# A change to a kernel

A Trainium2 kernel in Tile for eight cores. Each change is traced through the code before it is run; then its result is given, and at the end why.

## The inputs

From the reference program:

~~~python
kernel_name = 'mk_prb_d1_jaxref_r4_88d2cc'
~~~

The reference program's inputs, by name, type and shape, before any split over the cores:

~~~text
L0_attn_x: bfloat16 [16, 512, 256]
L0_attn_Wq: bfloat16 [256, 256]
L0_attn_Wk: bfloat16 [256, 256]
L0_attn_Wv: bfloat16 [256, 256]
L0_attn_Wo: bfloat16 [256, 256]
L0_attn_qn_w: bfloat16 [16]
L0_attn_kn_w: bfloat16 [16]
L0_ffn_centroids: bfloat16 [8, 256]
L0_ffn_ln_g: bfloat16 [256]
L0_ffn_ln_b: bfloat16 [256]
L0_ffn_w1: bfloat16 [8, 256, 1024]
L0_ffn_b1: bfloat16 [8, 1024]
L0_ffn_w2: bfloat16 [8, 1024, 256]
L0_ffn_b2: bfloat16 [8, 256]
~~~

## The kernel

This version passes the check below. Parts that the changes do not touch are left out, as marked.

~~~python
import numpy as np
from statistics import NormalDist
import concourse.bass as bass
import concourse.tile as tile
from concourse import mybir
F32 = mybir.dt.float32
BF16 = mybir.dt.bfloat16
I32 = mybir.dt.int32
ALU = mybir.AluOpType
ACT = mybir.ActivationFunctionType
AX = mybir.AxisListType
GROUPS = [list(range(8))]
SH8 = ("core_a", "core_b", "hbm")
ZS = 33.0
ROUNDS = 3
NS = 24
HALFWIN = 16.0
def input_shard_spec():
    return {
        "L0_ffn_w1": (SH8, None, None),
        "L0_ffn_b1": (SH8, None),
        "L0_ffn_w2": (SH8, None, None),
        "L0_ffn_b2": (SH8, None),
    }
class Plan:
    def __init__(self, nc, t0):
        self.names = {id(nc.vector): "V", id(nc.scalar): "S", id(nc.gpsimd): "G", id(nc.tensor): "T", id(nc.sync): "D"}
        self.t = dict.fromkeys("VSGTD", t0)
        self.acc = {}
        self.pools = {}
        self.order = {}
        self.live = {}
        self.holder = {}
        self.done = set()
        self.lock = None
        self.table = None
    def can_alloc(self, tag):
        o, n = self.order.setdefault(tag, []), self.pools[tag][1]
        return len(o) < n or o[-n] not in self.live
    def alloc(self, tag, shape, dt, name):
        tile = self.pools[tag][0](shape, dt, name)
        o, n = self.order[tag], self.pools[tag][1]
        if len(o) >= n:
            self.acc[tile.tensor.name] = self.acc.get(o[-n], [])
        o.append(tile.tensor.name)
        self.live[tile.tensor.name] = tag
        return tile
    def free(self, tile):
        self.live.pop(tile.tensor.name)
        self.holder.pop(tile.tensor.name, None)
    @staticmethod
    def span(ap):
        off = ap.offset
        if not isinstance(off, int):
            return 0, 1 << 30
        dims = [tuple(d) for d in ap.ap]
        inner = dims[1:]
        if dims[0][0] > 0:
            off %= dims[0][0]
        return off, off + sum(abs(s) * (n - 1) for s, n in inner if isinstance(s, int)) + 1
# ... lines 61 to 74 left out
    def size(ap):
        n = 1
        for _, c in list(ap.ap)[1:]:
            n *= c
        return n
# ... lines 80 to 114 left out
    def ready(self, eng, acc):
        t = 0.0
        for name, lo, hi, wr, _ in acc:
            for l, h, end, e, w in self.acc.get(name, ()):
                if (w or wr) and l < hi and lo < h:
                    t = max(t, end + (0.0 if e == eng == "T" else 0.13 if e == eng else 0.22))
        return t
# ... lines 122 to 157 left out
    def now(self, gen, marks=None):
        reply = None
        while True:
            try:
                v = gen.send(reply)
            except StopIteration:
                return
            reply = None
            if v[0] == "op":
                v[1][0](*v[1][1], **v[1][2])
            elif v[0] == "call":
                v[1]()
            else:
                ok, reply = self.handle(v)
                assert ok, v
                if v[0] == "mark" and marks is not None:
                    marks -= 1
                    if marks == 0:
                        return
    def run(self, seqs):
        heads = {}
        reply = {}
        seqs = {n: (g, b) for n, g, b in seqs}
        while seqs:
# ... lines 182 to 224 left out
            if best is None:
                if not seqs:
                    return
                raise RuntimeError("no sequence can go on: " + str({n: heads[n][:2] for n in seqs}))
            _, n, eng, op, acc, rdy = best; print("HD", n, eng, round(max(self.t[eng],rdy),2), " ".join(f"{m}:{v[0] if v[0] != "op" else v[2]}{v[1][0] if v[0]=="alloc" else v[1] if v[0]=="wait" else round(max(self.t[v[2]],self.ready(v[2],v[3])),2) if v[0]=="op" else 0}" for m, v in heads.items()))
            if op[0] == "call":
                s = max(self.t[eng], rdy)
# ... lines 232 to 238 left out
def op(f, *a, **k):
    return "op", (f, a, k)
def call(f, eng, reads, writes, dur, lat):
    return "call", f, eng, reads, writes, dur, lat
MARK = ("mark",)
def wait(e):
    return "wait", e
def alloc(*a):
    return "alloc", a
def free(t):
    return "free", t
def kernel(tc, ins, outs):
    nc = tc.nc
    with nc.allow_non_contiguous_dma("small parameter loads"):
        _body(tc, nc, ins, outs)
def _body(tc, nc, ins, outs):
# ... lines 255 to 257 left out
    V, S, G, T = nc.vector, nc.scalar, nc.gpsimd, nc.tensor
# ... lines 259 to 271 left out
    def row(v):
        return np.broadcast_to(np.asarray(v, float).reshape(-1), (128, np.size(v)))
# ... lines 274 to 287 left out
    sc_all = nc.dram_tensor("sc_all", [8, 8, 1024], F32)
    h_all = nc.dram_tensor("h_all", [2, 8, 128, 1024], BF16)
    slot_d = nc.dram_tensor("slot_d", [8448, 1], I32)
    ktok_d = nc.dram_tensor("ktok_d", [8192, 8], F32)
    from contextlib import ExitStack
    with ExitStack() as es:
        P = es.enter_context(tc.sbuf_pool(name="P", bufs=1))
        W = es.enter_context(tc.sbuf_pool(name="W", bufs=2))
# ... lines 296 to 299 left out
        def ptile(shape, dt, name):
            return P.tile(shape, dt, name=name)
        def gps(shape, dt, name):
            return ps_g.tile(shape, dt, name=name, tag="g")
        def cps(shape, dt, name):
            return ps_c.tile(shape, dt, name=name, tag="c")
# ... lines 306 to 319 left out
        def C(n):
            return cst[:, offs[n][0]:offs[n][1]]
        wraw = {}
        for i, n in enumerate(["Wk", "Wq", "Wv", "Wo"]):
            wraw[n] = ptile([128, 2, 256], BF16, "raw" + n)
# ... lines 325 to 330 left out
        idb = ptile([128, 128], BF16, "idb")
        G.tensor_scalar(out=idb[:], in0=iod[:], scalar1=0.0, scalar2=None, op0=ALU.is_equal)
# ... lines 333 to 337 left out
        io256b = ptile([128, 256], BF16, "io256b")
        G.tensor_copy(out=io256b[:], in_=io256[:])
# ... lines 340 to 350 left out
        RE = {mybir.EngineType.PE, mybir.EngineType.DVE, mybir.EngineType.Activation}
        def stats(h):
            js = slice(h * 4, h * 4 + 4)
            for j in range(h * 4, h * 4 + 4):
                yield op(V.bn_stats, out=st[:, j, :], in_=xo[:, j, :])
            for j in range(h * 4, h * 4 + 4):
                yield op(V.bn_aggr, out=mv[:, j, :], in_=st[:, j, :])
        def r12(h):
            js = slice(h * 4, h * 4 + 4)
            yield op(S.activation, out=rr[:, 2, js], in_=mv[:, js, 1], func=ACT.Ln, scale=1.0 + 1e-5, bias=eps10[:])
            yield op(S.activation, out=rr[:, 1, js], in_=rr[:, 2, js], func=ACT.Exp, scale=-0.5)
        def xnorm(b):
            for j in range(b * 4, b * 4 + 4):
                yield op(V.tensor_scalar, out=xn[:, j, :], in0=xo[:, j, :], scalar1=mean[:, j:j + 1], scalar2=rr[:, 0, j:j + 1], op0=ALU.subtract, op1=ALU.mult)
        def r1(h):
            js = slice(h * 4, h * 4 + 4)
            yield op(S.activation, out=rr[:, 3, js], in_=mv[:, js, 1], func=ACT.Ln, bias=eps5[:])
            yield op(S.activation, out=rr[:, 0, js], in_=rr[:, 3, js], func=ACT.Exp, scale=-0.5)
        def aps_(shape, dt, name):
            return ps_s.tile(shape, dt, name=name, tag="sp")
        WT = {}
        def wtr(n):
            WT[n] = ptile([128, 2, 256], BF16, "T" + n)
            wps = yield alloc("g", [128, 2, 256], BF16, "wps")
            for a in range(2):
                for k in range(2):
                    yield op(T.transpose, wps[:, k, a * 128:(a + 1) * 128], wraw[n][:, a, k * 128:(k + 1) * 128], idb[:])
            yield op(V.tensor_copy, out=WT[n][:], in_=wps[:])
            yield free(wps)
# ... lines 380 to 386 left out
        R = {}
        def prologue(b):
            bs = slice(b * 512, b * 512 + 512)
            def evac(out, in_):
                if b == 0:
                    return op(S.activation, out=out, in_=in_, func=ACT.Copy)
                else:
                    return op(V.tensor_copy, out=out, in_=in_)
# ... lines 395 to 407 left out
            qk = W.tile([128, 4, 512], BF16, name="qk", bufs=1)
            sq = W.tile([128, 4, 512], BF16, name="sq", bufs=1)
            m = 2 if b == 0 else 1
            for ni, n in enumerate(["Wk", "Wq"]):
                for d0 in range(0, 2, m):
# ... lines 413 to 417 left out
                    for dt in range(d0, d0 + m):
                        for k in range(2):
                            yield op(T.matmul, qps[:, dt - d0, :], lhsT=WT[n][:, k, dt * 128:(dt + 1) * 128], rhs=xnT[:, b * 4:b * 4 + 4, k, :], start=(k == 0), stop=(k == 1))
                    yield evac(qk[:, i0:i0 + m, :], qps[:])
                    yield free(qps)
                if b == 0:
                    yield op(V.tensor_tensor, out=sq[:, ni * 2:ni * 2 + 2, :], in0=qk[:, ni * 2:ni * 2 + 2, :], in1=qk[:, ni * 2:ni * 2 + 2, :], op=ALU.mult)
                else:
                    yield op(G.tensor_tensor, out=sq[:, ni * 2:ni * 2 + 2, :], in0=qk[:, ni * 2:ni * 2 + 2, :], in1=qk[:, ni * 2:ni * 2 + 2, :], op=ALU.mult)
                yield MARK
            msp = yield alloc("g", [128, 512], F32, "msp")
            for i in range(4):
                yield op(T.matmul, msp[32 * i:32 * i + 32, :], lhsT=hsel[:], rhs=sq[:, i, :], start=True, stop=True)
            rl = W.tile([128, 512], F32, name="rl", bufs=1)
            yield op(S.activation, out=rl[:], in_=msp[:], func=ACT.Ln, bias=epsr[:])
            yield free(msp)
            rsq = W.tile([128, 512], BF16, name="rsq", bufs=1)
            yield op(S.activation, out=rsq[:], in_=rl[:], func=ACT.Exp, scale=-0.5)
            yield MARK
            kn = qk[:, 0:2, :]
            for ni in range(2):
                for d0 in range(0, 2, m):
                    i0 = ni * 2 + d0
                    if b == 0:
                        rp = yield alloc("s", [128, 2, 512], F32, "rp")
                    else:
                        rp = yield alloc("g", [128, 1, 512], F32, "rp")
                    for dt in range(d0, d0 + m):
                        i = ni * 2 + dt
                        yield op(T.matmul, rp[:, dt - d0, :], lhsT=hexp[32 * i:32 * i + 32, :], rhs=rsq[32 * i:32 * i + 32, :], start=True, stop=True)
                    if ni == 0:
                        yield op(V.tensor_tensor, out=qk[:, i0:i0 + m, :], in0=qk[:, i0:i0 + m, :], in1=rp[:], op=ALU.mult)
                    else:
                        yield op(V.tensor_tensor, out=qh[:, d0:d0 + m, bs], in0=qk[:, i0:i0 + m, :], in1=rp[:], op=ALU.mult)
                    yield free(rp)
                if ni == 0:
                    yield op(V.tensor_scalar, out=kh[:, :, 0, bs], in0=kn, scalar1=mq[:, 0:1], scalar2=None, op0=ALU.mult)
                yield MARK
            yield op(V.tensor_scalar, out=kh[:, :, 1, bs], in0=kn, scalar1=mq[:, 1:2], scalar2=None, op0=ALU.mult)
            plan.done.add(("qk", b))
        def values(b):
            yield wait(("xnT", b))
            for j in range(b * 4, b * 4 + 4, 2):
                vps = yield alloc("g", [128, 2, 256], F32, "vps")
                for i in range(2):
                    for k in range(2):
                        yield op(T.matmul, vps[:, i, :], lhsT=xnT[:, j + i, k, :], rhs=WT["Wv"][:, k, :], start=(k == 0), stop=(k == 1))
                yield op(V.tensor_copy, out=va[:, j:j + 2, :, 0:16], in_=vps[:].rearrange("p j (h d) -> p j h d", d=16))
                yield free(vps)
            plan.done.add(("v", b))
        ons = {}
        probs = {}
        def exponentials(units):
            for b, dt, pr in units:
                yield wait(("qk", b))
                for gg in range(2):
                    probs[b, dt, pr, gg] = []
                    for kt in range(4):
                        sp = yield alloc("s", [128, 2, 512], F32, "sp")
                        for g2 in range(2):
                            g = gg * 2 + g2
                            yield op(T.matmul, sp[:, g2, :], lhsT=kh[32 * g:32 * g + 32, dt, pr, b * 512 + kt * 128:b * 512 + (kt + 1) * 128], rhs=qh[32 * g:32 * g + 32, dt, b * 512:b * 512 + 512], start=True, stop=True)
                        pt = yield alloc("pt", [128, 2, 512], BF16, "pt")
                        yield op(S.activation, out=pt[:], in_=sp[:], func=ACT.Exp)
                        yield free(sp)
                        probs[b, dt, pr, gg].append(pt)
                    plan.done.add(("pt", b, dt, pr, gg))
        oall = ps_o.tile([128, 3, 4, 2, 17], F32, name="oall")
        def averages(units):
            n, done = 0, []
            for b, dt, pr in units:
                yield wait(("v", b))
                if b not in ons:
                    ons[b] = W.tile([128, 4, 256], BF16, name="on")
                for gg in range(2):
                    yield wait(("pt", b, dt, pr, gg))
                    pts = probs[b, dt, pr, gg]
                    if n >= 3:
                        yield wait(("n",) + done[n - 3])
                    done.append((b, dt, pr, gg))
                    oacc = oall[:, n % 3]
                    n += 1
                    for g2 in range(2):
                        hd = dt * 8 + 4 * gg + 2 * g2 + pr
                        for qt in range(4):
                            for kt in range(4):
                                yield op(T.matmul, oacc[:, qt, g2, :], lhsT=pts[kt][:, g2, qt * 128:(qt + 1) * 128], rhs=va[:, b * 4 + kt, hd, :], start=(kt == 0), stop=(kt == 3))
                    for pt in pts:
                        yield free(pt)
                    plan.done.add(("av", b, dt, pr, gg))
                    todo.append((oacc, b, dt, pr, gg))
        todo = []
        def normalize(units):
            for b, dt, pr in units:
                for gg in range(2):
                    yield wait(("av", b, dt, pr, gg))
                    oacc = todo.pop(0)[0]
                    rc = W.tile([128, 4, 2], F32, name="rc")
                    yield op(V.reciprocal, out=rc[:], in_=oacc[:, :, :, 16])
                    yield op(V.tensor_tensor, out=ons[b][:].rearrange("p q (d g r e) -> p q d g r e", d=2, g=4, r=2)[:, :, dt, 2 * gg:2 * gg + 2, pr, :], in0=oacc[:, :, :, 0:16], in1=rc[:].unsqueeze(3).to_broadcast([128, 4, 2, 16]), op=ALU.mult)
                    plan.done.add(("n", b, dt, pr, gg))
                if (dt, pr) == (1, 1):
                    plan.done.add(("on", b))
        def epilogue(b):
            yield wait(("on", b))
            yield wait("xx")
            yield wait("Wo")
            yield wait(("hT", 7))
            for qt in range(4):
                j = b * 4 + qt
                tps = yield alloc("g", [128, 2, 128], BF16, "tps")
                for k in range(2):
                    yield op(T.transpose, tps[:, k, :], ons[b][:, qt, k * 128:(k + 1) * 128], idb[:])
                oT = W.tile([128, 2, 128], BF16, name="oT")
                yield op(V.tensor_copy, out=oT[:], in_=tps[:])
                yield free(tps)
                aps = yield alloc("g", [128, 256], F32, "aps")
                for k in range(2):
                    yield op(T.matmul, aps[:], lhsT=oT[:, k, :], rhs=WT["Wo"][:, k, :], start=(k == 0), stop=(k == 1))
                yield op(V.tensor_tensor, out=xx[:, j, :], in0=aps[:], in1=xx[:, j, :], op=ALU.add)
                yield free(aps)
                yield MARK
            plan.done.add(("ep", b))
        trib = ptile([128, 128], BF16, "trib")
        G.tensor_copy(out=trib[:], in_=C("tri"))
        onesb = ptile([128, 128], BF16, "onesb")
        G.memset(onesb[:], 1.0)
        pidc = ptile([128, 1], F32, "pidc")
        lng = ptile([128, 2], BF16, "lng")
        lnb = ptile([128, 2], BF16, "lnb")
        nc.sync.dma_start(out=lng[:], in_=ins["L0_ffn_ln_g"][:].rearrange("(k p) -> p k", p=128))
        nc.sync.dma_start(out=lnb[:], in_=ins["L0_ffn_ln_b"][:].rearrange("(k p) -> p k", p=128))
        b1 = ptile([128, 8], BF16, "b1")
        nc.sync.dma_start(out=b1[:], in_=ins["L0_ffn_b1"][0, :].rearrange("(k p) -> p k", p=128))
        b2 = ptile([128, 256], BF16, "b2")
        nc.sync.dma_start(out=b2[:], in_=ins["L0_ffn_b2"][0, :].partition_broadcast(128))
        w1 = ptile([128, 2, 1024], BF16, "w1")
        nc.sync.dma_start(out=w1[:], in_=ins["L0_ffn_w1"][0, :, :].rearrange("(k p) f -> p k f", p=128))
        w2 = ptile([128, 8, 256], BF16, "w2")
        nc.sync.dma_start(out=w2[:], in_=ins["L0_ffn_w2"][0, :, :].rearrange("(k p) f -> p k f", p=128))
        tie_t = ptile([128, 2, 256], F32, "tie_t")
        nc.sync.dma_start(out=tie_t[:].rearrange("p a b -> p (a b)"), in_=tie_d[:, :])
        G.tensor_copy(out=hsel[:], in_=C("hsel"))
        G.tensor_copy(out=hexp[:], in_=C("hexp"))
        xx = ptile([128, 8, 256], F32, "xx")
        K = ptile([128, 8, 64], F32, "K")
        plan = Plan(nc, 25.5)
        plan.pools = {"g": (gps, 2), "c": (cps, 1), "s": (aps_, 2), "gt": (lambda s, d, n: W.tile(s, d, name=n, bufs=3), 3), "pt": (lambda s, d, n: W.tile(s, d, name=n, bufs=10), 10)}
        D = ptile([128, 16, 64], F32, "D")
        G.memset(D[:, 0, :], 1.0)
        G.memset(D[:, 15, :], 0.0)
        cD = ptile([128, 16], F32, "cD")
        G.memset(cD[:, 0:1], 64.0)
        G.memset(cD[:, 15:16], 0.0)
        zero = ptile([128, 512], F32, "zero")
        G.memset(zero[:], 0.0)
        th3 = [ptile([128, 7, 3], F32, f"th3{i}") for i in range(ROUNDS)]
        G.tensor_copy(out=th3[0][:, :, 2], in_=C("th0"))
# ... lines 576 to 580 left out
        pl = ptile([128, 8, 3], BF16, "pl")
        G.tensor_copy(out=pl[:, :, 0], in_=C("cols")[:, 2:3].to_broadcast([128, 8]))
        G.memset(pl[:, :, 2], 1.0)
        lngf = ptile([128, 2], F32, "lngf")
        lnbf = ptile([128, 2], F32, "lnbf")
        b1f = ptile([128, 8], F32, "b1f")
        G.tensor_copy(out=lngf[:], in_=lng[:])
        G.tensor_copy(out=lnbf[:], in_=lnb[:])
        G.tensor_copy(out=b1f[:], in_=b1[:])
        xg = ptile([128, 8, 256], BF16, "xg")
        st2 = ptile([128, 8, 6], F32, "st2")
        mv2 = ptile([128, 8, 2], F32, "mv2")
        rr2 = ptile([128, 2, 8], F32, "rr2")
        hn = xg
        hinT = ptile([128, 2, 8, 128], BF16, "hinT")
        hT = ptile([128, 8, 1024], BF16, "hT")
        hrow = ptile([128, 8, 256], BF16, "hrow")
        ids = {}
        vp = V.partition_id()
        def gather(i0, i1):
            for i in range(i0, i1):
                yield op(G.indirect_dma_start, out=xg[:, i, :], out_offset=None, in_=x2, in_offset=bass.IndirectOffsetOnAxis(ap=ids[i], axis=0))
        cnts = [ptile([128, 8], BF16, f"cnt{i}") for i in range(ROUNDS)]
        for c in cnts:
            G.memset(c[:, 0:1], 64.0)
        def select():
            for rnd in range(ROUNDS):
                cnt, th = cnts[rnd], th3[rnd]
                prev = D[:, 0, :]
                for e in range(7):
                    al = W.tile([128, 64], F32, name="al", bufs=3)
                    yield op(V.scalar_tensor_tensor, out=al[:], in0=K[:, e, :], scalar=th[:, e, 2:3], in1=prev, op0=ALU.is_lt, op1=ALU.mult, accum_out=cnt[:, e + 1:e + 2])
                    prev = al[:]
                tp = yield alloc("c", [128, 7, 2], F32, "tp")
                yield op(T.matmul, tp[:, :, 0], lhsT=onesb[:], rhs=cnt[:, 0:7], start=True, stop=True)
                yield op(T.matmul, tp[:, :, 1], lhsT=onesb[:], rhs=cnt[:, 1:8], start=True, stop=True)
                yield op(V.tensor_tensor, out=th[:, :, 0:2], in0=tp[:], in1=upd, op=ALU.mult)
                yield free(tp)
                if rnd < ROUNDS - 1:
                    yield op(V.tensor_reduce, out=th3[rnd + 1][:, :, 2], in_=th[:], axis=AX.X, op=ALU.add)
                else:
                    thf = ptile([128, 7], F32, "thf")
                    yield op(V.tensor_reduce, out=thf[:], in_=th[:], axis=AX.X, op=ALU.add)
                    yield op(V.tensor_tensor, out=lohi[:], in0=thf[:].unsqueeze(2).to_broadcast([128, 7, 2]), in1=C("win").rearrange("p (e a) -> p e a", a=2), op=ALU.add)
            for e in range(7):
                yield op(V.scalar_tensor_tensor, out=D[:, 2 * e + 1, :], in0=K[:, e, :], scalar=lohi[:, e, 1:2], in1=D[:, 2 * e, :], op0=ALU.is_le, op1=ALU.mult, accum_out=cD[:, 2 * e + 1:2 * e + 2])
# ... lines 627 to 631 left out
            offp = yield alloc("c", [128, 24], F32, "offp")
            yield op(T.matmul, offp[:, 0:8], lhsT=trib[:], rhs=rows[:], start=True, stop=True)
            yield op(T.matmul, offp[:, 8:16], lhsT=onesb[:], rhs=rows[:], start=True, stop=True)
            offs_t = ptile([128, 16], F32, "offs_t")
            yield op(V.tensor_copy, out=offs_t[:], in_=offp[:, 0:16])
            yield free(offp)
            R["offs_t"] = offs_t
            plan.done.add("offs")
            U = ptile([128, 7, 64], F32, "U")
            yield op(V.tensor_tensor, out=U[:], in0=D[:, 1:14:2, :], in1=D[:, 2:15:2, :], op=ALU.subtract)
            amb = ptile([128, 64], F32, "amb")
            yield op(V.tensor_reduce, out=amb[:], in_=U[:].rearrange("p e c -> p c e"), axis=AX.X, op=ALU.add)
# ... lines 644 to 650 left out
            npp = yield alloc("c", [128, 2], F32, "npp")
            yield op(T.matmul, npp[:, 0:1], lhsT=trib[:], rhs=namb[:], start=True, stop=True)
            dv = ptile([128, 8], F32, "dv")
            yield op(V.tensor_copy, out=nambf[:], in_=npp[:, 0:1])
# ... lines 655 to 658 left out
            for i in range(8):
                yield op(V.tensor_scalar, out=OHc[:, i, :], in0=io256b[:], scalar1=dv[:, i:i + 1], scalar2=None, op0=ALU.is_equal)
            yield MARK
            pcp = yield alloc("c", [128, 2, 3], F32, "pcp")
            for t in range(2):
# ... lines 664 to 683 left out
            R.update(offs_t=offs_t, pc=pc, cs=cs, pcb=pcb, cdi=cdi)
            plan.done.add("cs")
        def own_list():
            yield wait("offs")
            offs_t = R["offs_t"]
            Df = D[:].rearrange("p (e a) c -> p e a c", a=2)
            cDf = cD[:].rearrange("p (e a) -> p e a", a=2)
            own = ptile([128, 64], F32, "own")
            yield op(V.tensor_tensor, out=own[:], in0=Df[:, bass.ds(vp, 1), 0, :].squeeze(1), in1=Df[:, bass.ds(vp, 1), 1, :].squeeze(1), op=ALU.subtract)
            oo = ptile([128, 2], F32, "oo")
            yield op(V.tensor_scalar, out=oo[:, 0:1], in0=offs_t[:, bass.ds(vp, 1)], scalar1=-2048.0, scalar2=None, op0=ALU.add)
            yield op(V.tensor_tensor, out=own[:], in0=own[:], in1=C("c64"), op=ALU.mult)
            mo = ptile([128, NS], F32, "mo")
            for k in range(NS // 8):
                yield op(V.max, out=mo[:, 8 * k:8 * k + 8], in_=own[:])
                if k < NS // 8 - 1:
                    own2 = W.tile([128, 64], F32, name="own2")
                    yield op(V.match_replace, out=own2[:], in_to_replace=mo[:, 8 * k:8 * k + 8], in_values=own[:], imm_value=0.0)
                    own = own2
            vo = ptile([128, NS], F32, "vo")
            yield op(V.tensor_scalar, out=vo[:], in0=mo[:], scalar1=0.5, scalar2=None, op0=ALU.is_ge)
            osc = ptile([128, NS], F32, "osc")
            yield op(V.scalar_tensor_tensor, out=osc[:], in0=C("ions"), scalar=oo[:, 0:1], in1=vo[:], op0=ALU.add, op1=ALU.mult)
            posi = ptile([128, NS], I32, "posi")
            yield op(V.tensor_scalar, out=posi[:], in0=osc[:], scalar1=2048.0, scalar2=None, op0=ALU.add)
            yield op(V.tensor_scalar, out=posi[:], in0=posi[:], scalar1=127, scalar2=None, op0=ALU.bitwise_and)
            lof = ptile([128, NS], F32, "lof")
            yield op(V.tensor_scalar, out=lof[:], in0=posi[:], scalar1=1.0, scalar2=None, op0=ALU.add)
            hif = ptile([128, NS], F32, "hif")
            yield op(V.scalar_tensor_tensor, out=hif[:], in0=osc[:], scalar=2049.0, in1=lof[:], op0=ALU.add, op1=ALU.subtract)
            co = ptile([128, NS], F32, "co")
            yield op(V.tensor_scalar, out=co[:], in0=mo[:], scalar1=-1.0, scalar2=64.0, op0=ALU.mult, op1=ALU.add)
            oh8 = ptile([128, NS, 8], BF16, "oh8")
            yield op(V.tensor_tensor, out=oh8[:], in0=hif[:].unsqueeze(2).to_broadcast([128, NS, 8]), in1=C("iota8h").unsqueeze(1).to_broadcast([128, NS, 8]), op=ALU.is_equal)
            rhs = ptile([128, NS, 16], BF16, "rhs")
            yield op(V.tensor_scalar, out=rhs[:, :, 0:8], in0=oh8[:], scalar1=C("cols")[:, 2:3], scalar2=None, op0=ALU.mult)
            yield op(V.tensor_tensor, out=rhs[:, :, 8:16], in0=oh8[:], in1=co[:].unsqueeze(2).to_broadcast([128, NS, 8]), op=ALU.mult)
            ohl = ptile([128, NS, 128], BF16, "ohl")
            lob = ptile([128, NS], BF16, "lob")
            yield op(V.tensor_copy, out=lob[:], in_=lof[:])
            for c in range(0, NS, NS // 2):
                yield op(V.tensor_tensor, out=ohl[:, c:c + NS // 2, :], in0=io256b[:, 0:128].unsqueeze(1).to_broadcast([128, NS // 2, 128]), in1=lob[:, c:c + NS // 2].unsqueeze(2).to_broadcast([128, NS // 2, 128]), op=ALU.is_equal)
            yield MARK
            lp = yield alloc("g", [128, 16], F32, "lp")
            for c in range(NS):
                yield op(T.matmul, lp[:], lhsT=ohl[:, c, :], rhs=rhs[:, c, :], start=(c == 0), stop=(c == NS - 1))
            lps = ptile([128, 16], F32, "lps")
            yield op(V.tensor_copy, out=lps[:], in_=lp[:])
            yield free(lp)
            tokf = ptile([128, 8], F32, "tokf")
            yield op(V.scalar_tensor_tensor, out=tokf[:], in0=lps[:, 0:8], scalar=64.0, in1=lps[:, 8:16], op0=ALU.mult, op1=ALU.add)
            toki = ptile([128, 7], I32, "toki")
            yield op(V.tensor_copy, out=toki[:], in_=tokf[:, 0:7])
            ids.update({i: toki[:, i:i + 1] for i in range(7)})
            R.update(tokf=tokf, oo=oo)
            plan.done.add("list")
            yield wait("cs")
            yield from gather(0, 4)
            plan.done.add("x03")
            yield from gather(4, 7)
            plan.done.add("x46")
        gts = {}
        def rank_tests():
            yield wait("cs")
            cs = R["cs"]
            for e in range(7):
                Rp = yield alloc("g", [128, 256], F32, "Rp")
                for t in range(2):
                    yield op(T.transpose, Rp[:, t * 128:(t + 1) * 128], cs[:, t, e:e + 1].to_broadcast([128, 128]), C("ident"))
                GT = yield alloc("gt", [128, 2, 256], BF16, "GT")
                for t in range(2):
                    yield op(V.scalar_tensor_tensor, out=GT[:, t, :], in0=Rp[:], scalar=cs[:, t, e:e + 1], in1=tie_t[:, t, :], op0=ALU.subtract, op1=ALU.is_lt)
                yield free(Rp)
                gts[e] = GT
                plan.done.add(("gt", e))
        def resolve():
            offs_t, pc, pcb = (R[n] for n in ("offs_t", "pc", "pcb"))
# ... lines 761 to 764 left out
            for e in range(7):
                yield wait(("gt", e))
                GT = gts[e]
# ... lines 768 to 774 left out
            sel = ptile([128, 2, 8], BF16, "sel")
            yield op(V.tensor_tensor, out=sel[:, :, 0:7], in0=alive[:, 0:7, :].rearrange("p e t -> p t e"), in1=alive[:, 1:8, :].rearrange("p e t -> p t e"), op=ALU.subtract)
            yield op(V.tensor_copy, out=sel[:, :, 7], in_=alive[:, 7, :])
            yield MARK
            prp = yield alloc("c", [128, 3, 8], F32, "prp")
            yield op(T.matmul, prp[:, 0, :], lhsT=trib[:], rhs=sel[:, 0, :], start=True, stop=True)
            yield op(T.matmul, prp[:, 1, :], lhsT=trib[:], rhs=sel[:, 1, :], start=True, stop=False)
            yield op(T.matmul, prp[:, 1, :], lhsT=onesb[:], rhs=sel[:, 0, :], start=False, stop=True)
            yield op(T.matmul, prp[:, 2, :], lhsT=onesb[:], rhs=sel[:, 0, :], start=True, stop=False)
            yield op(T.matmul, prp[:, 2, :], lhsT=onesb[:], rhs=sel[:, 1, :], start=False, stop=True)
            pre = ptile([128, 3, 8], F32, "pre")
            yield op(V.tensor_copy, out=pre[:], in_=prp[:])
            yield free(prp)
            yield wait("list")
            tokf, oo = R["tokf"], R["oo"]
            yield op(V.tensor_scalar, out=oo[:, 1:2], in0=offs_t[:, bass.ds(vp + 8, 1)], scalar1=-895.0, scalar2=None, op0=ALU.add)
# ... lines 791 to 793 left out
            for t in range(2):
                oh7 = W.tile([128, 128], BF16, name="oh7")
                oh7s.append(oh7)
                yield op(V.tensor_scalar, out=oh7[:], in0=io256b[:, 0:128], scalar1=l1[:, t:t + 1], scalar2=None, op0=ALU.is_equal)
            yield MARK
            lcp = yield alloc("c", [128, 2], F32, "lcp")
            for t in range(2):
# ... lines 801 to 811 left out
            R.update(pre=pre, sel=sel)
            plan.done.add("x7")
        def rows_definite():
            yield wait("x7")
            offs_t = R["offs_t"]
            M = ptile([128, 8, 64], F32, "M")
            yield op(G.tensor_tensor, out=M[:], in0=D[:, 0:16:2, :], in1=D[:, 1:16:2, :], op=ALU.subtract)
            sc = ptile([128, 8, 64], F32, "sc")
            yield op(V.tensor_tensor_scan, out=sc[:].rearrange("p e c -> p (e c)"), data0=M[:].rearrange("p e c -> p (e c)"), data1=zero[:], initial=-1.0, op0=ALU.add, op1=ALU.add)
# ... lines 821 to 823 left out
            yield op(G.tensor_scalar, out=base[:, 1:8], in0=base[:, 1:8], scalar1=-1.0, scalar2=None, op0=ALU.add)
            yield op(G.tensor_tensor, out=sc[:], in0=sc[:], in1=base[:].unsqueeze(2).to_broadcast([128, 8, 64]), op=ALU.add)
            yield op(G.tensor_tensor, out=sc[:], in0=sc[:], in1=M[:], op=ALU.mult)
            slot = ptile([128, 64], F32, "slot")
# ... lines 828 to 834 left out
            yield op(V.tensor_scalar, out=ri[:, 3, :], in0=sloti[:], scalar1=10, scalar2=9, op0=ALU.logical_shift_right, op1=ALU.logical_shift_left)
            yield op(V.tensor_tensor, out=ri[:, 0:2, :], in0=ri[:, 0:2, :], in1=ri[:, 2:4, :], op=ALU.bitwise_or)
            yield op(V.tensor_tensor, out=ri[:, 0, :], in0=ri[:, 0, :], in1=ri[:, 1, :], op=ALU.bitwise_or)
            yield op(nc.sync.dma_start, out=slot_d[0:8192, 0].rearrange("(p c) -> p c", p=128), in_=ri[:, 0, :])
            plan.done.add("rd")
        def rows_candidates():
            yield wait("rd")
            yield wait("x7")
            offs_t, pre, sel, cdi = (R[n] for n in ("offs_t", "pre", "sel", "cdi"))
            bc = ptile([128, 8], F32, "bc")
            yield op(V.scalar_tensor_tensor, out=bc[:], in0=offs_t[:, 8:16], scalar=4.0, in1=C("crow"), op0=ALU.mult, op1=ALU.add)
            crow = ptile([128, 2, 8], F32, "crow")
            yield op(V.scalar_tensor_tensor, out=crow[:], in0=pre[:, 0:2, :], scalar=4.0, in1=bc[:].unsqueeze(1).to_broadcast([128, 2, 8]), op0=ALU.mult, op1=ALU.add)
            yield op(G.tensor_tensor, out=crow[:], in0=crow[:], in1=sel[:], op=ALU.mult)
            crf = ptile([128, 2], F32, "crf")
            yield op(V.tensor_reduce, out=crf[:], in_=crow[:], axis=AX.X, op=ALU.add)
            cri = ptile([128, 2], I32, "cri")
            yield op(G.tensor_copy, out=cri[:], in_=crf[:])
            for t in range(2):
                yield op(G.indirect_dma_start, out=slot_d[:, :], out_offset=bass.IndirectOffsetOnAxis(ap=cdi[:, t:t + 1], axis=0), in_=cri[:, t:t + 1], in_offset=None)
            ridx = ptile([128, 8], I32, "ridx")
            yield op(nc.sync.dma_start, out=ridx[:].rearrange("p (b j) -> p b j", j=4), in_=slot_d[bass.ds(pid * 1024, 1024), 0].rearrange("(b p j) -> p b j", p=128, j=4))
            R.update(ridx=ridx)
        def prep(i0, i1):
            n = i1 - i0
            yield wait({0: "x03", 4: "x46", 7: "x7"}[i0])
            for i in range(i0, i1):
                yield op(V.bn_stats, out=st2[:, i, :], in_=xg[:, i, :])
                yield op(V.bn_aggr, out=mv2[:, i, :], in_=st2[:, i, :])
            yield op(S.activation, out=rr2[:, 1, i0:i1], in_=mv2[:, i0:i1, 1], func=ACT.Ln, scale=1.0 + 1e-5, bias=eps10[:])
            yield op(S.activation, out=rr2[:, 0, i0:i1], in_=rr2[:, 1, i0:i1], func=ACT.Exp, scale=-0.5)
            plan.done.add(("rs", i0))
            for i in range(i0, i1):
                yield op(V.tensor_scalar, out=hn[:, i, :], in0=xg[:, i, :], scalar1=mv2[:, i, 0:1], scalar2=rr2[:, 0, i:i + 1], op0=ALU.subtract, op1=ALU.mult)
            yield MARK
            for k in range(2):
                hps = yield alloc("g", [128, n, 128], BF16, "hps")
                for i in range(i0, i1):
                    yield op(T.transpose, hps[:, i - i0, :], hn[:, i, k * 128:(k + 1) * 128], idb[:])
                yield op(V.tensor_scalar, out=hinT[:, k, i0:i1], in0=hps[:], scalar1=lngf[:, k:k + 1], scalar2=lnbf[:, k:k + 1], op0=ALU.mult, op1=ALU.add)
                yield free(hps)
            plan.done.add(("in", i0))
        def ffn1(i0, i1):
            yield wait(("in", i0))
            for f in range(8):
                fps = yield alloc("g", [128, (i1 - i0) * 128], F32, "fps")
                for k in range(2):
                    yield op(T.matmul, fps[:], lhsT=w1[:, k, f * 128:(f + 1) * 128], rhs=hinT[:, k, i0:i1, :].rearrange("p a b -> p (a b)"), start=(k == 0), stop=(k == 1))
                yield op(S.activation, out=hT[:, f, i0 * 128:i1 * 128], in_=fps[:], func=ACT.Gelu_apprx_tanh, bias=b1f[:, f:f + 1])
                yield free(fps)
            plan.done.add(("hT", i0))
        def ffn2(i0, i1):
            yield wait(("hT", i0))
            ops = yield alloc("c", [128, 2, 256], F32, "ops")
            for i in range(i0, i1):
                for f in range(8):
                    yield op(T.matmul, ops[:, i % 2, :], lhsT=hT[:, f, i * 128:(i + 1) * 128], rhs=w2[:, f, :], start=(f == 0), stop=(f == 7))
                yield op(V.tensor_tensor, out=hrow[:, i, :], in0=ops[:, i % 2, :], in1=b2[:], op=ALU.add)
            yield free(ops)
        def ret(t):
            with tc.collective(replica_groups=GROUPS, shared_outs=[h_all[t]], sems=1) as cc:
                (recv,) = cc.sems
                inc = cc.remote_dma_broadcast_einops(h_all[t], hrow[:, t * 4:t * 4 + 4, :].rearrange("p j d -> p (j d)"), remote_sem=recv, repeat="R p f -> S R p f")
                cc.wait_inc(recv, inc, acquire=[h_all[t]])
        def start():
            cg = ptile([8, 256], F32, "cg")
            csum = ptile([8, 2], F32, "csum")
# ... lines 902 to 907 left out
            yield op(V.scalar_tensor_tensor, out=cjunk[:], in0=cg[:], scalar=1.0, in1=cg[:], op0=ALU.mult, op1=ALU.mult, accum_out=csum[:, 1:2])
            yield op(V.tensor_tensor, out=cg[:], in0=cg[:], in1=c3[:, 0, :], op=ALU.subtract)
            yield op(V.tensor_scalar, out=csum[:, 1:2], in0=csum[:, 1:2], scalar1=float(ZS ** 2), scalar2=1e-30, op0=ALU.mult, op1=ALU.add)
            yield op(V.tensor_copy, out=c3[:, 1, :], in_=cg[:])
            yield op(V.tensor_tensor, out=cg[:], in0=cg[:], in1=c3[:, 1, :], op=ALU.subtract)
            yield op(V.tensor_copy, out=c3[:, 2, :], in_=cg[:])
            cinv = ptile([8, 1], F32, "cinv")
            yield op(S.activation, out=cinv[:], in_=csum[:, 1:2], func=ACT.Ln)
            yield op(S.activation, out=cinv[:], in_=cinv[:], func=ACT.Exp, scale=-0.5)
            yield MARK
            yield op(V.tensor_copy, out=qkf[:], in_=qk16[:])
            yield op(V.tensor_scalar, out=qw[:], in0=qkf[:, 0:1], scalar1=qkf[:, 1:2], scalar2=0.25, op0=ALU.mult, op1=ALU.mult)
# ... lines 920 to 923 left out
            for h in range(2):
                xps = yield alloc("g", [128, 4, 2, 128], BF16, "xps")
                for j in range(4):
                    for k in range(2):
                        yield op(T.transpose, xps[:, j, k, :], xo[:, h * 4 + j, k * 128:(k + 1) * 128], idb[:])
                if h == 0:
                    yield op(S.activation, out=xT[:, 0:4], in_=xps[:], func=ACT.Copy)
                else:
                    yield op(V.tensor_copy, out=xT[:, 4:8], in_=xps[:])
                yield free(xps)
            cT_ps = yield alloc("c", [128, 2, 3, 8], BF16, "cT_ps")
            for k in range(2):
                for i in range(3):
                    yield op(T.transpose, cT_ps[:, k, i, :], c3[:, i, k * 128:(k + 1) * 128], idb[:8, :8])
            cT = ptile([128, 2, 3, 8], BF16, "cT")
            yield op(V.tensor_copy, out=cT[:], in_=cT_ps[:])
            yield free(cT_ps)
            yield MARK
            sps = yield alloc("c", [128, 8, 24], F32, "sps")
            for j in range(8):
# ... lines 944 to 946 left out
            yield free(sps)
            yield op(V.tensor_tensor, out=key[:], in0=key[:], in1=rr[:, 1, :].unsqueeze(2).to_broadcast([128, 8, 8]), op=ALU.mult)
            yield MARK
            for h in range(2):
                kps = yield alloc("g", [8, 512], F32, "kps")
# ... lines 952 to 962 left out
        def share_keys():
            with tc.collective(replica_groups=GROUPS, shared_outs=[sc_all[:, :, :]], sems=1) as cc:
                (recv,) = cc.sems
                inc = cc.remote_dma_broadcast_einops(sc_all[:, :, :], kT[:], remote_sem=recv, repeat="R p f -> S R p f")
                cc.wait_inc(recv, inc, acquire=[sc_all[:, :, :]])
            for r in range(8):
                eng = nc.sync
                eng.dma_start(out=K[r * 16:(r + 1) * 16], in_=sc_all[r].rearrange("e (n c) -> n e c", c=64))
        hb = xg
        fo = hb
        every = [ptile([128, 8, 1024], BF16, f"every{b}") for b in range(2)]
        o2 = out[:, :, :].rearrange("b n d -> (b n) d").rearrange("(r b p j) d -> b p r (j d)", b=2, p=128, j=4)
        def share_out(b):
            with tc.collective(replica_groups=GROUPS, shared_outs=[every[b][:]], sems=1) as cc:
                (recv,) = cc.sems
                inc = cc.remote_dma_broadcast_einops(every[b][:], fo[:, b * 4:b * 4 + 4, :].rearrange("p j d -> p (j d)"), remote_sem=recv, repeat="R p f -> S p R f")
                cc.wait_inc(recv, inc, acquire=[every[b][:]])
        def finish():
            yield wait("ridx")
            yield wait("ret")
            ridx = R["ridx"]
            for b in range(2):
                for j in range(b * 4, b * 4 + 4):
                    yield op(G.indirect_dma_start, out=hb[:, j, :], out_offset=None, in_=h_all[:, :, :, :].rearrange("g r p (j d) -> (g r p j) d", d=256), in_offset=bass.IndirectOffsetOnAxis(ap=ridx[:, j:j + 1], axis=0))
                yield wait(("ep", b))
                for j in range(b * 4, b * 4 + 4):
                    yield op(V.tensor_tensor, out=fo[:, j, :], in0=xx[:, j, :], in1=hb[:, j, :], op=ALU.add)
                yield call(lambda: share_out(b), "G", [fo.tensor.name], [every[b].tensor.name], 1.0, 6.0)
                for hh in range(4):
                    yield op(nc.sync.dma_start, out=o2[b][:, hh * 2:hh * 2 + 2], in_=every[b][:, hh * 2:hh * 2 + 2, :])
        def first_inputs():
            yield from rest0
        def candidate_rows():
            ka = ptile([128, 64, 8], F32, "ka")
            yield op(G.tensor_copy, out=ka[:], in_=K[:].rearrange("p e c -> p c e"))
            yield op(nc.sync.dma_start, out=ktok_d[:, :].rearrange("(p c) e -> p c e", p=128), in_=ka[:])
            plan.done.add("ktok")
        def second_inputs():
            yield from r1(1)
            yield from xnorm(1)
            plan.done.add("xn1")
            yield from prologue(1)
        def value_tiles0():
            yield from wtr("Wv")
            yield from values(0)
        def value_tiles1():
            yield wait(("v", 0))
            yield from values(1)
            yield from wtr("Wo")
            plan.done.add("Wo")
        def sums():
            yield wait("xn1")
            for j in range(8):
                yield op(G.tensor_tensor, out=xx[:, j, :], in0=xn[:, j, :], in1=xo[:, j, :], op=ALU.add)
            plan.done.add("xx")
        def choice():
            yield from select()
            yield from resolve()
        def rows():
            yield from rows_definite()
            yield from rows_candidates()
            plan.done.add("ridx")
        def experts_in():
            for i0, i1 in ((0, 4), (4, 7), (7, 8)):
                yield from prep(i0, i1)
        def experts():
            yield wait(("rs", 7))
            yield "lock", "experts"
            for i0, i1 in ((0, 4), (4, 7), (7, 8)):
                yield from ffn1(i0, i1)
            yield "lock", None
        def experts_out():
            for i0, i1 in ((0, 4), (4, 7), (7, 8)):
                yield from ffn2(i0, i1)
                if i0 == 0:
                    yield call(lambda: ret(0), "G", [hrow.tensor.name], ["h_all"], 1.0, 8.0)
            yield call(lambda: ret(1), "G", [hrow.tensor.name], ["h_all"], 1.0, 8.0)
            plan.done.add("ret")
        units = [(b, dt, pr) for b in range(2) for dt in range(2) for pr in range(2)]
        with tc.manual_schedule(engines={mybir.EngineType.PE, mybir.EngineType.DVE, mybir.EngineType.Activation, mybir.EngineType.Pool}):
            s0 = start()
            plan.now(s0, 1)
            plan.now(stats(0))
            plan.now(r1(0))
            plan.now(xnorm(0))
            plan.now(wtr("Wk"))
            plan.now(wtr("Wq"))
            rest0 = prologue(0)
            plan.now(rest0, 1)
            plan.now(s0, 1)
            plan.now(rest0, 1)
            plan.now(s0, 1)
            plan.now(rest0, 1)
            plan.now(s0, 1)
            plan.acc[K.tensor.name] = [(0, 1 << 30, 33.0, "D", True)]
            plan.run([("choice", choice(), 0.5), ("ranks", rank_tests(), 0.4), ("list", own_list(), 0.3), ("first", first_inputs(), 0.4), ("exp", exponentials(units), 0.3), ("avg", averages(units), -0.1),
                      ("norm", normalize(units), 0.3), ("second", second_inputs(), 0.45), ("values0", value_tiles0(), 0.35), ("values1", value_tiles1(), 0.15),
                      ("sums", sums(), -0.3), ("ktok", candidate_rows(), 0.0),
                      ("rows", rows(), 0.1), ("in", experts_in(), 0.35), ("experts", experts(), 0.5), ("out", experts_out(), 0.4),
                      ("ep0", epilogue(0), -0.2), ("ep1", epilogue(1), 0.2), ("finish", finish(), 0.1)])
~~~

## The check

Each version is built for the chip and then run in the instruction-level simulator with its race detector on. The run must end, and the outputs must be finite and agree with the reference within bounds. A version can fail by a data race, a semaphore race, a deadlock, NaN or inf, wrong values, a read of memory that it has not written, or a refusal by the build. The simulator fills memory that was never written with NaN and refuses most reads of bytes that still belong to an earlier tile. Tile gives a tile its slot at its first write; tiles of one tag take their slots in the order in which the code first writes them, while other ready work may be reordered; a deadlock over slots is found when the kernel is built.

## Change 1, to the kernel above

~~~diff
--- before.py
+++ after.py
@@ -507,15 +507,30 @@
                     plan.done.add(("av", b, dt, pr, gg))
                     todo.append((oacc, b, dt, pr, gg))
         todo = []
+        past = []
         def normalize(units):
             for b, dt, pr in units:
                 for gg in range(2):
                     yield wait(("av", b, dt, pr, gg))
                     oacc = todo.pop(0)[0]
+                    past.append((b, dt, pr, gg))
+                    if len(past) > 3:
+                        yield wait(("div",) + past[-4])
+                    raw = W.tile([128, 4, 2, 17], F32, name="raw", bufs=3)
+                    yield op(V.tensor_copy, out=raw[:], in_=oacc)
+                    plan.done.add(("n", b, dt, pr, gg))
+                    raws.append(raw)
+                    plan.done.add(("raw", b, dt, pr, gg))
+        raws = []
+        def divide(units):
+            for b, dt, pr in units:
+                for gg in range(2):
+                    yield wait(("raw", b, dt, pr, gg))
+                    raw = raws.pop(0)
                     rc = W.tile([128, 4, 2], F32, name="rc")
-                    yield op(V.reciprocal, out=rc[:], in_=oacc[:, :, :, 16])
-                    yield op(V.tensor_tensor, out=ons[b][:].rearrange("p q (d g r e) -> p q d g r e", d=2, g=4, r=2)[:, :, dt, 2 * gg:2 * gg + 2, pr, :], in0=oacc[:, :, :, 0:16], in1=rc[:].unsqueeze(3).to_broadcast([128, 4, 2, 16]), op=ALU.mult)
-                    plan.done.add(("n", b, dt, pr, gg))
+                    yield op(G.tensor_scalar, out=rc[:], in0=raw[:, :, :, 16], scalar1=-1.0, scalar2=None, op0=ALU.pow)
+                    yield op(G.tensor_tensor, out=ons[b][:].rearrange("p q (d g r e) -> p q d g r e", d=2, g=4, r=2)[:, :, dt, 2 * gg:2 * gg + 2, pr, :], in0=raw[:, :, :, 0:16], in1=rc[:].unsqueeze(3).to_broadcast([128, 4, 2, 16]), op=ALU.mult)
+                    plan.done.add(("div", b, dt, pr, gg))
                 if (dt, pr) == (1, 1):
                     plan.done.add(("on", b))
         def epilogue(b):
@@ -719,10 +734,11 @@
             yield op(V.tensor_scalar, out=rhs[:, :, 0:8], in0=oh8[:], scalar1=C("cols")[:, 2:3], scalar2=None, op0=ALU.mult)
             yield op(V.tensor_tensor, out=rhs[:, :, 8:16], in0=oh8[:], in1=co[:].unsqueeze(2).to_broadcast([128, NS, 8]), op=ALU.mult)
             ohl = ptile([128, NS, 128], BF16, "ohl")
-            lob = ptile([128, NS], BF16, "lob")
-            yield op(V.tensor_copy, out=lob[:], in_=lof[:])
-            for c in range(0, NS, NS // 2):
-                yield op(V.tensor_tensor, out=ohl[:, c:c + NS // 2, :], in0=io256b[:, 0:128].unsqueeze(1).to_broadcast([128, NS // 2, 128]), in1=lob[:, c:c + NS // 2].unsqueeze(2).to_broadcast([128, NS // 2, 128]), op=ALU.is_equal)
+            for c in range(NS):
+                if c % 3 == 0:
+                    yield op(V.tensor_scalar, out=ohl[:, c, :], in0=io256b[:, 0:128], scalar1=lof[:, c:c + 1], scalar2=None, op0=ALU.is_equal)
+                else:
+                    yield op(G.tensor_scalar, out=ohl[:, c, :], in0=io256b[:, 0:128], scalar1=lof[:, c:c + 1], scalar2=None, op0=ALU.is_equal)
             yield MARK
             lp = yield alloc("g", [128, 16], F32, "lp")
             for c in range(NS):
@@ -865,7 +881,7 @@
             yield op(S.activation, out=rr2[:, 0, i0:i1], in_=rr2[:, 1, i0:i1], func=ACT.Exp, scale=-0.5)
             plan.done.add(("rs", i0))
             for i in range(i0, i1):
-                yield op(V.tensor_scalar, out=hn[:, i, :], in0=xg[:, i, :], scalar1=mv2[:, i, 0:1], scalar2=rr2[:, 0, i:i + 1], op0=ALU.subtract, op1=ALU.mult)
+                yield op(G.tensor_scalar, out=hn[:, i, :], in0=xg[:, i, :], scalar1=mv2[:, i, 0:1], scalar2=rr2[:, 0, i:i + 1], op0=ALU.subtract, op1=ALU.mult)
             yield MARK
             for k in range(2):
                 hps = yield alloc("g", [128, n, 128], BF16, "hps")
@@ -1055,8 +1071,8 @@
             plan.now(rest0, 1)
             plan.now(s0, 1)
             plan.acc[K.tensor.name] = [(0, 1 << 30, 33.0, "D", True)]
-            plan.run([("choice", choice(), 0.5), ("ranks", rank_tests(), 0.4), ("list", own_list(), 0.3), ("first", first_inputs(), 0.4), ("exp", exponentials(units), 0.3), ("avg", averages(units), -0.1),
-                      ("norm", normalize(units), 0.3), ("second", second_inputs(), 0.45), ("values0", value_tiles0(), 0.35), ("values1", value_tiles1(), 0.15),
+            plan.run([("choice", choice(), 0.5), ("ranks", rank_tests(), 0.4), ("list", own_list(), 0.45), ("first", first_inputs(), 0.8), ("exp", exponentials(units), 0.3), ("avg", averages(units), -0.1),
+                      ("norm", normalize(units), 0.6), ("div", divide(units), 0.3), ("second", second_inputs(), 0.45), ("values0", value_tiles0(), 0.35), ("values1", value_tiles1(), 0.15),
                       ("sums", sums(), -0.3), ("ktok", candidate_rows(), 0.0),
                       ("rows", rows(), 0.1), ("in", experts_in(), 0.35), ("experts", experts(), 0.5), ("out", experts_out(), 0.4),
                       ("ep0", epilogue(0), -0.2), ("ep1", epilogue(1), 0.2), ("finish", finish(), 0.1)])
~~~

### Trace

1. The diff, hunk by hunk.
 - `normalize`: adds `past`, `raws` and tag `raw` (pool W, `bufs=3`, [128,4,2,17] F32). It copies the PSUM slice `oacc` with VectorE and marks `("n",...)` and `("raw",...)`.
 - New `divide`: GpSimd reads `raw`, writes `rc` (W, 2 slots) and `ons[b]`, and marks `("div",...)` and `("on", b)`.
 - `own_list`: drops `lob` and two 3-D compares; writes `ohl[:, c, :]` in 24 `tensor_scalar` calls, 8 on VectorE and 16 on GpSimd.
 - `prep`: moves the write of `hn` (same tile as `xg`) from VectorE to GpSimd.
 - `plan.run`: adds sequence `"div"`; changes the numbers of `list`, `first` and `norm`.

2. Slots of `raw`. Are there ever four live copies? Each trip does `past.append(...)` and then `if len(past) > 3: yield wait(("div",) + past[-4])`. There are 8 units of 2 groups, so 16 trips.
 - Trips 1 to 3: `len(past)` is 1, 2, 3, no wait; slots 0, 1, 2.
 - Trip 4: `past[-4]` is the first group; its `div` is marked only after both GpSimd ops of that group have been yielded and resumed. Slot 0 is then reused.
 - Trip 9: `past[-4]` is group 6, slot 2, and trip 9 takes slot 2 ((9-1)%3 = 2).
 - Trip 16: waits for group 13, slot 0, and takes slot 0.
 The `W.tile` call comes after the wait, so every reader of the old copy is already in the program. The VectorE copy then depends on GpSimd reads placed earlier. No slot cycle arises here.

3. Can the sequences wait in a ring? `averages` waits `("n",) + done[n - 3]` before reusing one third of `oall`. `normalize` needs `("av",...)` of its group and `div` of three groups back. `divide` needs only `("raw",...)`, set by `normalize`, and takes no `alloc` slot. For group 4: `av4` needs `n1`; `n1` needs `av1`; `n4` needs `av4` and `div1`; `div1` needs `raw1`. Every edge goes to an earlier group or an earlier stage, so the waits have a start.

4. Is `oall` overwritten before its values are saved? `("n",...)` is now marked after the VectorE copy is yielded, which reads the whole `oacc`, 17 columns included. The later matmuls into that third come after the copy in the program, so the read-before-write dependency is seen. `divide` never touches PSUM, which matters because the Trainium skill's page on PSUM says that GpSimd cannot access it. `oall` takes 3*4*2*17*4 = 1632 bytes, one bank: another group's PE writes and the VectorE copy share that bank. Tile serializes two engines on one bank within one tensor, so the new copy stands where the old reciprocal and multiply stood. The copy reads only its own third, whose sums are complete, and the copy alters no has-written bits.

5. Does `divide` compute the same thing? `raw[:, :, :, 16]` is [128,4,2], matching `rc`. `pow` with scalar -1.0 gives the reciprocal of a sum of exponentials, which is positive. `in0` is `raw[:, :, :, 0:16]`, [128,4,2,16]; `rc` is broadcast over 16; the output slice of `ons[b]` fixes `dt` and `pr` and takes two of `g`, also [128,4,2,16]. `raws` is appended in group order after the copy is issued and popped in the same order. First trip: b=0, dt=0, pr=0, gg=0. Last: b=1, dt=1, pr=1, gg=1. The pairing holds.
 Legality: all operands lie in SBUF, F32 in and BF16 out, at partition 0. The pages do not list `pow` for GpSimd either way; this remains the residual risk of a refusal.

6. `rc` has two slots and is now written and read by GpSimd only. The third `rc` is created after the multiply of the first is in the program. GpSimd does not order its cores by program order alone, but `raw`, `rc` and `ons` are read on the same partition that was written, and Tile adds the semaphores.

7. Is `("on", b)` marked too early? The unchanged lines `if (dt, pr) == (1, 1):` and `plan.done.add(("on", b))` now end `divide`, after both `gg` trips. For b=0 the mark comes after group 8's multiply, for b=1 after group 16's. `epilogue` waits for it before its transposes read `ons[b]`. `ons[b]` is created in `averages` before any `av` mark, hence before `divide` indexes it. Its first writer is now GpSimd, b=0 before b=1, with two slots for two tiles.

8. `ohl`. Does each of 24 columns get one writer? `c % 3 == 0` covers 0, 3, ..., 21 (8 on VectorE); the other 16 go to GpSimd. Middle, c=12: VectorE; last, c=23: GpSimd. Each writes 128 columns. The matmul loop over `NS` follows and reads every `ohl[:, c, :]`. `lof` is `posi + 1`, with `posi` masked by 127, so 1 to 128: exact in BF16 and F32, so dropping `lob` changes no comparison. The scalar is a [128,1] F32 column, as in the `oh7` op. `lob` has no other printed reader. Disjoint slices of one tile on two engines share no bytes, so these writes do not conflict.

9. `hn` on GpSimd. `hn = xg`, so the op reads and writes the same [128,256] BF16 slice in place, element for element at one address. Scalars `mv2[:, i, 0:1]` and `rr2[:, 0, i:i + 1]` are both F32. The writers before it: the gather DMA to `xg[:, i, :]`, VectorE `bn_aggr` to `mv2`, ScalarE to `rr2`, all earlier in the sequence. `bn_stats` reads `xg` before the overwrite, in another engine, and this write-after-read is traced on the tile. The transposes come next. `hb = xg` is refilled in `finish` after `ret`, which depends on the experts. No lost wait appears.

10. GpSimd's queue is longer now: gathers, collective calls and new elementwise ops share it. Could an early op there block something that must come first? The printed sequences emit one global sequence, each op after the marks that it waits for, and engine orders are taken from it. A GpSimd op thus waits only on ops already emitted. `ret(0)` waits for the other cores' broadcasts; each core emits its broadcast before its own wait, with its inputs already emitted. The lock for `experts` is entered after `("rs", 7)`; `ffn1` then waits `("in", i0)`, whose `hn` ops are on GpSimd and need no ScalarE. `run` and `handle` are partly left out, so how the lock filters is not shown.

11. Do the changed numbers do harm? They are the third items that `run` receives, apparently preferences; the choice itself is in the left-out lines. Waits and `can_alloc` guard correctness in the printed parts, so they move order only. Another order could still hold `g` slots awkwardly, but in the printed users each `g` slot is freed after ops with no wait on a mark; `rank_tests` holds `Rp` across an `alloc("gt")`, whose release is in the left-out part of `resolve`.

12. Space: `raw` adds 3*544 = 1632 bytes per partition, `lob` gives back only 48 bytes of data. The total cannot be formed with lines left out; growth is small.

13. Weighing. No step reaches a failure. The riskiest new access is the reuse of a `raw` slot while GpSimd may still read it, closed by `yield wait(("div",) + past[-4])` together with Tile's dependency. What remains is acceptance of `ALU.pow` and pointer scalars on GpSimd, and the planner's unseen lines. The forecast is that the version passes.

Verdict before the run: it passes the check (chance of passing: 85 in 100).

### Result

The version was refused by the build.

~~~text
AssertionError: tensor_scalar on nc.gpsimd: op0=pow and op1=bypass must each be one of bypass, add, subtract, mult, max, min, is_equal, is_gt, is_ge, is_le, is_lt, the Pool engine's TENSOR_SCALAR op set (neuron-cc: NCC_IXCG966 "Instruction engine check failed (Pool)"; a bit-vector op pair is a Vector-engine-only form there, NCC_IBIR766). not_equal and the bit-vector ops run on nc.vector.tensor_scalar; divide, pow, mod and abs_max on neither engine's tensor_scalar
~~~

## Trying a fix

Step 5 named this risk, and step 13 kept it. The message refuses `op0=pow` on `nc.gpsimd`: that is the `rc` line of `divide`, the only printed `ALU.pow`. A repair needs a legal reciprocal; `V.reciprocal` on the SBUF copy `raw` supplies it and leaves the multiply on GpSimd.

~~~diff
--- before.py
+++ after.py
@@ -529,5 +529,5 @@
                     raw = raws.pop(0)
                     rc = W.tile([128, 4, 2], F32, name="rc")
-                    yield op(G.tensor_scalar, out=rc[:], in0=raw[:, :, :, 16], scalar1=-1.0, scalar2=None, op0=ALU.pow)
+                    yield op(V.reciprocal, out=rc[:], in_=raw[:, :, :, 16])
                     yield op(G.tensor_tensor, out=ons[b][:].rearrange("p q (d g r e) -> p q d g r e", d=2, g=4, r=2)[:, :, dt, 2 * gg:2 * gg + 2, pr, :], in0=raw[:, :, :, 0:16], in1=rc[:].unsqueeze(3).to_broadcast([128, 4, 2, 16]), op=ALU.mult)
                     plan.done.add(("div", b, dt, pr, gg))
~~~

The original kernel already used `V.reciprocal` on this shape, and the change's other GpSimd `tensor_scalar` ops use `is_equal`, `subtract` and `mult`, all in the listed set. `rc` now crosses from VectorE to GpSimd; each reuse of its two slots follows the earlier multiply in the program, so Tile orders it. The space total with 1632 more bytes and the left-out planner lines remain risks, both judged small. Chance of passing: 86 in 100.

The patched version was refused by the build.

~~~text
ValueError: Not enough space for pool "W" with 42.40625 kb per partition, max_allocated=0 in MemoryType.SB. There was 41.65625 kb per partition left
Pool allocated at kernel.py:295
~~~

### A second try, on top of the first

The first fault is gone: `pow` is no longer refused. It hid a lack of space. Pool "W" needs 42.40625 kb per partition and 41.65625 kb is left, 768 bytes too few. The change's `raw` holds 4*2*17*4 = 544 bytes in each of three slots, 1632 in all, while dropping `lob` returned only 48 bytes of data. A repair must supply 768 bytes. Two slots of `raw` save 544, with the wait moved to the group two back. The missing 224 come from `own`, a 256-byte tile in P: it is dead once `match_replace` has written `own2`, so it can use the two slots of tag `own2`. This keeps `raw` in F32 and keeps the early copy out of PSUM.

~~~diff
--- before.py
+++ after.py
@@ -515,7 +515,7 @@
                     oacc = todo.pop(0)[0]
                     past.append((b, dt, pr, gg))
-                    if len(past) > 3:
-                        yield wait(("div",) + past[-4])
-                    raw = W.tile([128, 4, 2, 17], F32, name="raw", bufs=3)
+                    if len(past) > 2:
+                        yield wait(("div",) + past[-3])
+                    raw = W.tile([128, 4, 2, 17], F32, name="raw", bufs=2)
                     yield op(V.tensor_copy, out=raw[:], in_=oacc)
                     plan.done.add(("n", b, dt, pr, gg))
@@ -704,5 +704,5 @@
             Df = D[:].rearrange("p (e a) c -> p e a c", a=2)
             cDf = cD[:].rearrange("p (e a) -> p e a", a=2)
-            own = ptile([128, 64], F32, "own")
+            own = W.tile([128, 64], F32, name="own2")
             yield op(V.tensor_tensor, out=own[:], in0=Df[:, bass.ds(vp, 1), 0, :].squeeze(1), in1=Df[:, bass.ds(vp, 1), 1, :].squeeze(1), op=ALU.subtract)
             oo = ptile([128, 2], F32, "oo")
~~~

W falls to 41.875 kb and the room beside P grows to 41.90625 kb, so 32 bytes remain, if no rounding takes them. Group k now waits for the divide of group k-2, which needs only earlier groups, so no ring forms. The third tile of tag `own2` reuses the slot of `own` after its last VectorE reader. The thin margin and left-out planner lines, which first run only after this build stage, are the main risks. Chance of passing: 80 in 100.

The patched version passed the check.

The run confirms that the build accepts the patch and that it passes the check; it was not run on a chip. It cures both faults and keeps the copy and the GpSimd multiply, giving up the GpSimd reciprocal and a third `raw` slot. One slot with `past[-2]` would also fit by the count. "first run only after this build stage" is false: W's total already counts tiles that `plan.run` creates.

## Why change 1 failed

An op written for GpSimd has to be in the Pool engine's set for that instruction. That rule comes from the build's message. Before the change the reciprocal was a VectorE instruction of its own.

The second rule is that every slot of every tag in a pool, unless tiles are placed with `offset=`, takes its bytes in each partition, and the pool has to fit in what the open pools before it leave. Without the three slots of `raw`, W took 40.8125 kb, which fitted.

On a chip neither fault is met, since the build refuses the version.

On a chip. The build refuses this version, so no program exists and nothing reaches a chip.

The trace in hindsight. Step 5 went wrong. It found the line and said "The pages do not list `pow` for GpSimd either way", then left it as "the residual risk of a refusal". It judged the arithmetic, "`pow` with scalar -1.0 gives the reciprocal", and never established that the Pool instruction accepts the op. Step 13 then named slot reuse of `raw` as the riskiest access, although it listed acceptance of `ALU.pow` on GpSimd as still open.

The printed code gave a warning: reciprocals and inverse roots are made with `V.reciprocal` or with `ACT.Ln` and `ACT.Exp`, and `ALU.pow` appears nowhere in the printed kernel. That is a hint; the op set itself stands only in the message.

Step 12 counted 1632 bytes correctly and saw that the total could not be formed, but then concluded "growth is small". Growth decides nothing without the room that is left, and step 13 dropped space from its list of what remained. The second refusal turned on it.

Step 8 calls the F32 `lof` column "as in the `oh7` op", but the dtype of `l1` is not printed; the GpSimd compare is borne out by the patched version, which keeps it and passes. Step 10 is also wrong where it has `ret(0)` wait for the other cores' broadcasts: `cc.wait_inc` as written there only declares the coming count and itself holds no engine, and this core's later accesses of `h_all[t]` are among what waits for that count. That error has no part in either refusal. The slot argument of step 2 was for three slots; the run that passed used two, with the wait moved to match.

To carry over. When a change moves arithmetic to `nc.gpsimd.tensor_scalar`, check each ALU op against the Pool op set, and treat an op not shown to be accepted there as an open refusal, above slot questions already closed; by the message, `pow`, `divide`, `mod` and `abs_max` are refused in `tensor_scalar` on both GpSimd and VectorE. When a change adds a tag or slots, count slots times bytes, and keep space as an open refusal while the room left is unknown.
